# A change to a kernel

A Trainium2 kernel in raw Bass. Each change is traced through the code before it is run; then its result is given, and at the end why.

## The inputs

From the reference program:

~~~python
kernel_name = 'mk_flamingo_gated_d4_seqx_r4_8a89f1'
~~~

The reference program's inputs, by name, type and shape:

~~~text
x: float32 [8, 256, 256]
ctx_768: float32 [8, 256, 192]
mask_BxS_bk0: bool [8, 256]
g_xattn: float32 [4]
g_ffn: float32 [4]
L0_xattn_Wv: float32 [128, 256]
L0_xattn_bv: float32 [128]
L0_xattn_Wt: float32 [128, 192]
L0_xattn_bt: float32 [128]
L0_ffn_router_w: float32 [8, 256]
L0_ffn_router_b: float32 [8]
L0_ffn_w1: float32 [8, 256, 1024]
L0_ffn_b1: float32 [8, 1024]
L0_ffn_w2: float32 [8, 1024, 256]
L0_ffn_b2: float32 [8, 256]
L0_ffn_gamma: float32 [256]
L0_ffn_beta: float32 [256]
L1_xattn_Wq: float32 [256, 256]
L1_xattn_Wkv: float32 [512, 192]
L1_ffn_Wg: float32 [8, 256]
L1_ffn_W1: float32 [8, 682, 256]
L1_ffn_W2: float32 [8, 682, 256]
L1_ffn_W3: float32 [8, 256, 682]
L2_xattn_w_q: float32 [256, 1024]
L2_xattn_w_k: float32 [192, 1024]
L2_xattn_w_v: float32 [192, 1024]
L2_xattn_w_o: float32 [1024, 256]
L2_xattn_b_o: float32 [256]
L2_ffn_gate_w: float32 [8, 256]
L2_ffn_gate_bias: float32 [8]
L2_ffn_w1: float32 [8, 256, 256]
L2_ffn_w3: float32 [8, 256, 256]
L2_ffn_w2: float32 [8, 256, 256]
L2_ffn_sw1: float32 [512, 256]
L2_ffn_sw3: float32 [512, 256]
L2_ffn_sw2: float32 [256, 512]
L3_xattn_Wq: float32 [256, 256]
L3_xattn_bq: float32 [256]
L3_xattn_Wk: float32 [192, 256]
L3_xattn_bk: float32 [256]
L3_xattn_Wv: float32 [192, 256]
L3_xattn_bv: float32 [256]
L3_xattn_Wo: float32 [256, 256]
L3_xattn_bo: float32 [256]
L3_ffn_g_info: float32 [12, 2, 256]
L3_ffn_W_qkv: float32 [256, 768]
L3_ffn_W_proj: float32 [256, 256]
L3_ffn_b_proj: float32 [256]
~~~

## The kernel

This version passes the check below. Parts that the changes do not touch are left out, as marked.

~~~python
import math
from collections import defaultdict
from contextlib import ExitStack
import concourse.bass as bass
from concourse import mybir
F32 = mybir.dt.float32
U8 = mybir.dt.uint8
I32 = mybir.dt.int32
F32R = mybir.dt.float32r
ALU = mybir.AluOpType
ACT = mybir.ActivationFunctionType
AXX = mybir.AxisListType.X
RMAX = bass.bass_isa.ReduceOp.max
P = 128
B, S, D = 8, 256, 256
T = S // P
NT = B * T
DC = D // P
CTX, CK = 192, 96
NH = 16
# ... lines 21 to 23 left out
ROWS = 256
# ... lines 25 to 31 left out
NE = 8
# ... lines 33 to 38 left out
PAIRS = NH // 2
FIRST_ROOM = 5
def by_pool(h):
    return h
# ... lines 43 to 56 stand in the diff
        self.kdim = P if own else CK
        self.top = 50 if own else 48
        self.vs = 17
        self.loads = 160 if own else 96
        self.base = defaultdict(int)
        self.place, self.used = {}, [0] * ROOMS
# ... lines 63 to 82 left out
L2X = Attn("l2x", 64, 0.125)
# ... lines 84 to 87 left out
        self.name, self.f, self.ring, self.cuts, self.slots, self.shared = name, f, ring, cuts, slots, shared
# ... lines 89 to 91 left out
        self.first = NBLK if shared else 0
        self.jobs = [tuple(range(shared))] * self.first + [(shared + k,) for k in range(NE + DYN)]
        self.sets = shared + NE + DYN
# ... lines 95 to 131 left out
L1F = Mix("l1f", F1, 2, (1536, 2816), 14, 0)
L2F = Mix("l2f", F2, 5, (1024,), 14, 2)
# ... lines 134 to 149 left out
        self.k, self.per = 0, per
# ... lines 151 to 154 left out
    def link(self, ins):
        self.k += 1
        ins.then_inc(self.sem, 1)
        self.eng.wait_ge(self.sem, self.base + self.k)
def build(nc, a, out, layers=8):
    ctx = ExitStack()
    with ctx:
# ... lines 162 to 168 left out
        bank = [ctx.enter_context(nc.psum_tensor(f"bank{k}", [P, 512], F32)) for k in range(8)]
        x = sb("x", [P, NT, D])
        ident = sb("ident", [P, P])
# ... lines 172 to 174 left out
        tgx = sb("tgx", [P, 4])
# ... lines 176 to 186 left out
        wo = {s.name: sb(f"wo_{s.name}", [P, DC, D]) for s in (L3X, L3F)}
        bo = {s.name: sb(f"bo_{s.name}", [P, D]) for s in (L2X, L3X, L3F)}
# ... lines 189 to 193 left out
        EW = expert_size(F1)
# ... lines 195 to 229 left out
        ew = under("ew", [P, 2, EW])
# ... lines 231 to 257 left out
        xn = sb("xn", [P, T, D])
        xt = sb("xt", [P, DC, S])
        ct = sb("ct", [CK, 2, S])
# ... lines 261 to 265 left out
        q8 = cut(8 * S).rearrange("p (g s) -> p g s", g=8)
        qT = q8
        kT = cut(8 * S).rearrange("p (g s) -> p g s", g=8)
# ... lines 269 to 274 stand in the diff
        xtb = [xt, xt2]
        guided = 1200
        sq = [arena[:, guided + k * 512:guided + (k + 1) * 512] for k in range(2)]
# ... lines 278 to 300 left out
        tmp = scr[:, 0:D]
        z = scr[:, D:2 * D]
        nmax = sb("nmax", [P, NH + 1, T])
        esum = sb("esum", [P, NH, T])
        rec = sb("rec", [P, NH])
        recs = sb("recs", [P, T, NH])
        idle = sb("idle", [P, 3])
# ... lines 308 to 310 left out
        mhalf = sb("mhalf", [P, 2 * NH]); minus1 = sb("minus1", [P, 2 * T])
        strict = sb("strict", [P, P])
        second = sb("second", [P, NT, NE])
# ... lines 314 to 330 left out
        def xnb(b, t):
            return xn[:, t, :] if b == 0 else on[t][:, :]
        names = ("x_in", "w0_in", "w0f_in", "att_in", "consts", "tanh", "phase", "out_done", "w3_in", "w2a_in", "w2b_in",
                 "xn", "xnT", "xt", "rq", "rd", "zero")
# ... lines 335 to 342 stand in the diff
                   "w0", "w1", "w2", "w3", "w4", "wd0", "wd1", "wd2", "wd3", "wd4", "wh", "ws", "xg0", "xg1", "xg2", "xg3",
                   "ys0", "ys1", "ys2", "ys3", "tp", "xh", "xl", "a", "sil", "hid", "y", "yo", "dve")
        L2F.base.update(L1F.total)
        sm = group("sim", "q", "sq", "qc", "prod", "sums", "sqrt", "dve", "pool")
        pk = group("pk", *L1X.total, "dve", "mr", "mc", "qi", "bv", "bp")
# ... lines 348 to 353 left out
        n_phase = {"l0x": 1, "l0f": 2, "l1x": 3, "l1f": 4, "l2x": 5, "l2f": 6, "l3x": 7, "sim": 8, "l3f": 9}
        order = [["l0x"], ["l0f"], ["l1x"], ["l1f"], ["l2x"], ["l2f"], ["l3x"], ["sim", "l3f"]]
        run = [n for l in order[:layers] for n in l]
        attn = {s.name: s for s in (L2X,)}
        packs = {s.name: s for s in (L1X, L3X, L3F)}
        asked, requests = {}, 0
        for n, one in (("l0x", 1 + B), ("l0f", 1 + B), ("l1x", B), ("l1f", 1), ("l2x", B), ("l2f", 1), ("l3x", B),
                       ("sim", 2)):
            asked[n] = requests
            requests += one
        for n, m in (("l0x", l0x), ("l0f", l0f), ("sim", sm), ("l2x", ph["l2x"])):
# ... lines 365 to 371 stand in the diff
        def _(sp):
            sp.dma_start(x[:, :, :], a["x"].rearrange("b (t p) d -> p (b t) d", p=P)).then_inc(g["x_in"], 16)
            for dst, src in ((w0v[:, :, :], a["w0v"]), (w0t[:, :, :], a["w0t"]), (b0v[:, :], a["b0v"]),
# ... lines 375 to 386 stand in the diff
            contexts("l0x", l0x["ct"], l0x["vt"], 1)
            def load_set(s, w, src, free_up=None, free_down=None):
                n = w - s.shared
                if n < 0:
                    src = src[NE + w, :, :]
                elif n < NE:
                    src = src[n, :, :]
                else:
                    sp.wait_ge(mo["dy"], s.base["dy"] + 1)
                    e = sp.value_load(dyni[0:1, 0, n - NE:n - NE + 1], min_val=0, max_val=NE - 1)
                    src = src[bass.ds(e, 1), :, :].rearrange("o p w -> (o p) w")
                if free_up:
                    sp.wait_ge(mo["a"], free_up)
                for part in range(s.parts):
                    sp.dma_start(weights(ew, s, w, part), src[:, s.columns(part)]).then_inc(mo[s.loaded(w, part)[0]], 16)
                if free_down:
# ... lines 403 to 409 stand in the diff
                m, r, at = mo, rooms[s.name], s.base
                def block(k):
                    e = k - s.first
                    if e < NE:
                        return slice(e * (XROWS // ROWS), e * (XROWS // ROWS) + 1)
                    return bass.ds(sp.value_load(dyni[0:1, 1, e - NE:e - NE + 1], min_val=0, max_val=BLOCKS - 1), 1)
                def rows_for(k):
                    e = k - s.first
                    if e == 0:
                        sp.wait_ge(m["sc"], at["sc"] + 16 * 2 * NT)
                    if e == NE:
                        sp.wait_ge(m["dy"], at["dy"] + 1)
                    if e >= 4:
                        sp.wait_ge(m["tp"], at["tp"] + k - 3)
# ... lines 424 to 441 left out
            def packing(s):
# ... lines 443 to 446 left out
                def maxima(n, c):
                    b, k = s.place[f"m{c}", n]
                    sp.wait_ge(m[f"mf{b}"], at[f"mf{b}"] + k + 1)
                    for j in range(2):
                        r0 = 64 * j + s.top
                        sp.dma_start(qpack[n % 3][r0:r0 + 2, 4 * c:4 * c + 4, :].bitcast(F32),
                                     nmT[c][8 * j:8 * j + 8, :]).then_inc(m[f"nl{c}"], 16)
                def rows_of(pack, hl, j, parts, done):
                    for slot, part in enumerate(parts):
                        r0 = 64 * j + 16 * slot
                        sp.dma_start(pack[r0:r0 + 16, :, :].bitcast(F32), hl[:, part, j, :].bitcast(F32)).then_inc(done, 16)
                def masks_of(n, pack, j, row, done):
                    for t in range(T):
                        r0 = 32 * (n % 2 * T + t) + row
# ... lines 461 to 466 left out
                for n in range(-3, B):
                    ahead = 0 <= n + 2 < B
# ... lines 469 to 479 left out
                    if ahead:
# ... lines 481 to 484 left out
                        sp.wait_ge(m["ks"], at["ks"] + 2 * n + 6)
# ... lines 486 to 494 left out
            if "l1x" in run:
                packing(L1X)
            if "l1f" in run:
# ... lines 498 to 505 stand in the diff
            if "l3f" in run:
                packing(L3F)
            sp.wait_ge(g["phase"], len(run))
            sp.dma_start(out.rearrange("b (t p) d -> p (b t) d", p=P), x[:, :, :]).then_inc(g["out_done"], 16)
            sp.wait_ge(g["out_done"], 16)
        @block.gpsimd
        def _(pool):
            nc.gpsimd.memset(ident[:, :], 0.0).then_inc(g["consts"], 1)
# ... lines 514 to 520 left out
            nc.gpsimd.memset(mhalf[:, :], -0.5).then_inc(g["consts"], 1)
            nc.gpsimd.memset(minus1[:, :], -1.0).then_inc(g["consts"], 1)
# ... lines 523 to 573 left out
            def root(m, k, out_, in_, power):
                pool.wait_ge(g["rq"], m["asked"] + k)
                nc.gpsimd.tensor_tensor(out_, in_, power, ALU.pow).then_inc(g["rd"], 1)
# ... lines 577 to 610 left out
                def filled(what, n):
                    b, k = s.place[what, n]
                    pool.wait_ge(m[f"mf{b}"], at[f"mf{b}"] + k + 1)
# ... lines 614 to 692 left out
                    for sem_, jobs, pairs in (("w2b_in", 22, later2[2:4]), ("w2a_in", 23, later2[0:2])):
# ... lines 694 to 699 left out
            def gather(s, n):
                m, at = mo, s.base
                if n >= 3:
                    pool.wait_ge(m["ga"], at["ga"] + n - 2)
                for t in range(T):
                    for w in range(2):
                        nc.gpsimd.indirect_dma_start(
                            rooms[s.name].back[n % 3][:, w, t, :], None, all_rows,
                            bass.IndirectOffsetOnAxis(ap=sli[:, w, n * T + t:n * T + t + 1], axis=0))\
                            .then_inc(m[f"gt{n % 3}"], 16)
            for name in run:
# ... lines 711 to 725 left out
                elif name == "sim":
                    root(sm, 1, rstda[:, :], rstda[:, :], mhalf[:, 0:NT])
                    root(sm, 2, ss[:, 0:NH], ss[:, 0:NH], mhalf[:, 0:NH])
                    pool.wait_ge(sm["dve"], SIM_STEPS_BEFORE)
# ... lines 730 to 755 stand in the diff
        @block.vector
        def _(dve):
            V = nc.vector
            stt, ts, tt = V.scalar_tensor_tensor, V.tensor_scalar, V.tensor_tensor
            def root(m, k, ins):
                ins.then_inc(g["rq"], 1)
                dve.wait_ge(g["rd"], m["asked"] + k)
# ... lines 763 to 772 left out
            def stats_of(n):
                for t in range(T):
                    ins = V.bn_stats(bsta[:, n * T + t, :], x[:, n * T + t, :])
                return ins
# ... lines 777 to 785 left out
            def normalise(n, b):
                for t in range(T):
                    r = bass.ds(n * T + t, 1)
                    ts(xnb(b, t), x[:, n * T + t, :], mva[:, r, 0], rstda[:, r],
                       ALU.subtract, ALU.mult).then_inc(g["xn"], 1)
            def add_to_x(n, t, branch, scalar):
                return stt(x[:, n * T + t, :], branch, scalar, x[:, n * T + t, :], ALU.mult, ALU.add)
            def similarity():
# ... lines 794 to 797 left out
                def finish(n, b):
                    dve.wait_ge(l0x["rows"], n + 1)
                    for t in range(T):
                        ch.link(ts(tmp, bank[5][:, 0:S], norms[:, t:t + 1], 1.0 / COS_EPS, ALU.mult, ALU.min))
                        ch.link(tt(tmp, bank[2 + b][:, t * S:(t + 1) * S], tmp, ALU.mult))
                        ch.link(add_to_x(n, t, tmp, tgx[:, 0:1]))
                    V.memset(idle[:, 1:2], 0.0).then_inc(l0x["fin"], 1)
# ... lines 805 to 820 left out
            def feed_forward():
# ... lines 822 to 824 left out
                def step(n, b, first, last):
# ... lines 826 to 833 left out
                    V.memset(idle[:, 1:2], 0.0).then_inc(l0f["yc"], 1)
# ... lines 835 to 841 left out
                V.memset(idle[:, 0:1], 0.0).then_inc(g["phase"], 1)
            def add_rows(ch, s, n):
                m, at = mo, s.base
                dve.wait_ge(m[f"gt{n % 3}"], at[f"gt{n % 3}"] + 16 * 2 * T * (n // 3 + 1))
                for w in range(2):
                    for t in range(T):
                        r = n * T + t
                        ins = stt(x[:, r, :], rooms[s.name].back[n % 3][:, w, t, :], gw[:, w, r:r + 1], x[:, r, :],
                                  ALU.mult, ALU.add)
                    ch.link(ins)
                V.memset(idle[:, 0:1], 0.0).then_inc(m["ga"], 1)
            def attention(s, gi):
# ... lines 854 to 859 stand in the diff
                    V.memset(idle[:, 0:1], 0.0)
                    for t in range(T):
# ... lines 862 to 924 stand in the diff
                ch = Chain(dve, m["dve"], at["dve"])
                gate = (tgf if s.own else tgx)[:, gi:gi + 1]
                def made(what, n):
                    b, k = s.place[what, n]
                    dve.wait_ge(m[f"mp{b}"], at[f"mp{b}"] + k + 1)
                    return bank[FIRST_ROOM + b], m[f"mf{b}"]
                def filled(what, n):
                    b, k = s.place[what, n]
                    dve.wait_ge(m[f"mf{b}"], at[f"mf{b}"] + k + 1)
                def statistics(n):
                    for t in range(T):
                        ins = V.bn_stats(bst[:, t, :], x[:, n * T + t, :])
                    ch.link(ins)
                    for t in range(T):
                        ins = V.bn_aggr(mv[:, t, :], bst[:, t, :])
                    ch.link(ins)
                    ts(rstd[:, :], mv[:, :, 1], LN_EPS, None, ALU.add).then_inc(g["rq"], 1)
                def normal(n):
                    if n > 0:
                        made("xT", n - 1)
                    if not s.own:
                        dve.wait_ge(g["rd"], asked[s.name] + n + 1)
                    for t in range(T):
                        r = n * T + t
                        mean, scale = (mva[:, r, 0:1], rstda[:, r:r + 1]) if s.own else (mv[:, t, 0:1], rstd[:, t:t + 1])
                        ts(xn[:, t, :], x[:, r, :], mean, scale, ALU.subtract, ALU.mult).then_inc(g["xn"], 1)
                def maximum(n, h):
                    c, j, r = h // 8, h % 2, h % 8 // 2
                    dve.wait_ge(m["s"], at["s"] + n * NH + h + 1)
                    V.tensor_reduce(nmf[:, c, :, j, r], bank[h % 2][:, :].rearrange("p (t k) -> p t k", t=T),
                                    AXX, ALU.max, negate=True).then_inc(m["mx"], 1)
# ... lines 956 to 1013 left out
                def finish(n):
                    src, done = made("y", n)
                    dve.wait_ge(m["xb"], at["xb"] + n + 1)
                    rows = x[:, n * T:(n + 1) * T, :]
                    stt(rows, src[:, :].rearrange("p (t d) -> p t d", t=T), gate, rows, ALU.mult, ALU.add).then_inc(done, 1)
# ... lines 1019 to 1202 left out
            def guide():
# ... lines 1204 to 1213 left out
                def step(n, b, first, last):
# ... lines 1215 to 1218 left out
                    heads = bass.ds(n * T * NH, T * NH)
# ... lines 1220 to 1224 left out
                    V.tensor_reduce(ssq[:, heads], by_head(sq[b]), AXX, ALU.add).then_inc(sm["qc"], 1)
# ... lines 1226 to 1279 left out
        def _(act):
            A = nc.scalar.activation
            def copy(dst, src):
                return A(dst, src, ACT.Copy)
            def turned(name, n, b=0, first_bank=6):
                act.wait_ge(g["xnT"], entries(name, n) + 1)
                copy(xtb[b][:, :, :], bank[first_bank + b][:, :].rearrange("p (c s) -> p c s", c=DC))\
                    .then_inc(g["xt"], 1)
            def similarity():
                turned("l0x", 0)
                def step(n, b, first, last):
# ... lines 1291 to 1293 left out
                    for k, bias in enumerate((b0v, b0t)):
                        A(qT[:, k, :], bank[k][:, 0:S], ACT.Identity, bias=bias[:, 0:1]).then_inc(l0x["vtc"], 1)
                    for k, bias in enumerate((b0v, b0t)):
                        A(kT[:, k, :], bank[k][:, 0:S], ACT.Square, bias=bias[:, 0:1]).then_inc(l0x["vtc"], 1)
                steps(act, step)
            def feed_forward():
                turned("l0f", 0, 0, 4)
                def step(n, b, first, last):
                    for j in range(F0 // P):
                        act.wait_ge(l0f["h"], n * (F0 // P) + j + 1)
                        A(hid0[:, j, :], bank[j % 4][:, 0:S], ACT.Relu, bias=b01[:, j:j + 1]).then_inc(l0f["hc"], 1)
                    if not last:
                        turned("l0f", n + 1, 1 - b, 4)
# ... lines 1307 to 1355 stand in the diff
                    b, k = s.place[what, n]
                    act.wait_ge(m[f"mp{b}"], at[f"mp{b}"] + k + 1)
                    return bank[FIRST_ROOM + b], m[f"mf{b}"]
                def halves(t):
                    return t[:, :].rearrange("p (c s) -> p c s", c=2)
                def turned(n):
# ... lines 1362 to 1364 left out
                    copy(xt[:, :, :], halves(src)).then_inc(done, 1)
                def projected(what, n, dst, used, bias):
                    if n > 0:
                        act.wait_ge(m[used], at[used] + 2 * n)
# ... lines 1369 to 1375 left out
                def values(n):
                    src, done = made("v", n)
                    copy(v16[n % 4][:, :, :].rearrange("p t (h e) -> p t h e", h=NH)[:, :, :, 0:16],
                         src[:, :].rearrange("p (t h e) -> p t h e", t=T, h=NH)).then_inc(done, 1)
# ... lines 1380 to 1384 left out
                def gathered(n, f):
                    act.wait_ge(m["pv"], at["pv"] + n * 4 + 2 * f + 2)
                    if n > 0 and f == 0:
                        made("z1", n - 1)
                    copy(oT16[:, 2 * f:2 * f + 2, :], halves(bank[4])).then_inc(m["oc"], 1)
                def exponent(n, h):
                    i = n * NH + h
                    act.wait_ge(m["st"], at["st"] + i + 1)
                    if i >= 8:
                        act.wait_ge(m["pv"], at["pv"] + (i - 8) // 4 + 1)
                    A(pT16[i % 8][:, :], bank[2 + h % 2][:, :], ACT.Exp, scale=s.qscale).then_inc(m["e"], 1)
# ... lines 1396 to 1424 left out
                for n in range(-3, B + 1):
                    ahead = 0 <= n + 3 < B
# ... lines 1427 to 1521 left out
        def _(pe):
            mm, tr = nc.tensor.matmul, nc.tensor.transpose
# ... lines 1524 to 1568 left out
            def feed_forward():
                nj = F0 // P
                turn("l0f", 0, 0, 4)
                def step(n, b, first, last):
                    pe.wait_ge(g["xt"], entries("l0f", n) + 1)
# ... lines 1574 to 1585 left out
                    for t in range(T):
                        for j in range(nj):
                            ins = mm(bank[6 + t][:, 0:D], hid0[:, j, t * P:(t + 1) * P], w02[:, j, :],
                                     start=j == 0, stop=j == nj - 1)
                        ins.then_inc(l0f["y"], 1)
                steps(pe, step)
# ... lines 1592 to 1703 stand in the diff
                keyed = xT16 if s.own else cT16
                def room(what, n):
                    b, k = s.place[what, n]
                    if at[f"mf{b}"] + k > 0:
                        pe.wait_ge(m[f"mf{b}"], at[f"mf{b}"] + k)
                    return bank[FIRST_ROOM + b], m[f"mp{b}"]
                def filled(what, n):
                    b, k = s.place[what, n]
                    pe.wait_ge(m[f"mf{b}"], at[f"mf{b}"] + k + 1)
                def turned(n):
                    pe.wait_ge(g["xn"], entered(s.name, n) * T + T)
# ... lines 1715 to 1782 left out
                def values(n, gr):
# ... lines 1784 to 1817 left out
                def finish(n):
                    filled("w", n)
                    to, done = room("y", n)
                    for t in range(T):
                        for c in range(DC):
                            ins = mm(to[:, t * D:(t + 1) * D], onT[:, t * DC + c, :], wo[s.name][:, c, :],
                                     start=c == 0, stop=c == DC - 1)
                    ins.then_inc(done, 1)
# ... lines 1826 to 2036 left out
    shared = [(n["L2_ffn_sw1"][F2 * e:F2 * e + F2], n["L2_ffn_sw3"][F2 * e:F2 * e + F2],
               n["L2_ffn_sw2"][:, F2 * e:F2 * e + F2]) for e in range(2)]
    we2 = np.stack([per_expert(n["L2_ffn_w1"][e], n["L2_ffn_w3"][e], n["L2_ffn_w2"][e]) for e in range(NE)]
                   + [per_expert(*t) for t in shared])
# ... lines 2041 to 2073 left out
~~~

## The check

Each version is built for the chip and then run in the instruction-level simulator with its race detector on. The run must end, and the outputs must be finite and agree with the reference within bounds. A version can fail by a data race, a semaphore race, a deadlock, NaN or inf, wrong values, a read of memory that it has not written, or a refusal by the build. The simulator fills memory that was never written with NaN and refuses most reads of bytes that still belong to an earlier tile.

## Change 1, to the kernel above

~~~diff
--- before.py
+++ after.py
@@ -43,14 +43,18 @@
 class Attn:
     def __init__(self, name, d, qscale):
         self.name, self.d, self.qscale = name, d, qscale
-        self.rows, self.per = 64, P // 64
-        self.groups = NH // self.per
+        self.groups = NH // 2
         self.width = NH * d
         self.kdim, self.kt = CK, 2
-        self.qjobs = self.groups // 2
-        self.vjobs = T * self.width // 512
-        self.jobs = [j % 7 for j in range(12)]
-        self.fills = self.groups // 2
+        self.units = [("xT", "k0"), ("q0", "q1"), ("q2", "q3"), ("k1", "k2"), ("y", "y"), ("k3", "v0"), ("v1", "v2"),
+                      ("v3", None)]
+        self.place, used = {}, 0
+        for n in range(-1, B + 1):
+            for what in [u for pair in self.units for u in pair if u]:
+                at = n - 1 if what == "y" else n + 1
+                if 0 <= at < B and (what, at) not in self.place:
+                    self.place[what, at] = used
+                    used += 1
 class Packed:
     def __init__(self, name, qscale, mask=False, bias=False, clip=False, proj=False, own=False):
         self.name, self.qscale, self.mask, self.bias, self.clip, self.proj, self.own = name, qscale, mask, bias, clip, proj, own
@@ -269,6 +273,11 @@
         v = cut(T * NH * 64).rearrange("p (t n) -> p t n", t=T)
         prob = [cut(512) for _ in range(5)]
         probT = [cut(512) for _ in range(6)]
+        spare = ew[:, :, :].rearrange("p u w -> p (u w)")
+        prob.append(spare[:, 0:512])
+        qTb = [qT, spare[:, 512:512 + 8 * S].rearrange("p (g s) -> p g s", g=8)]
+        kTb = [kT, spare[:, 512 + 8 * S:512 + 16 * S].rearrange("p (g s) -> p g s", g=8)]
+        vb = [v, spare[:, 512 + 16 * S:512 + 16 * S + T * NH * 64].rearrange("p (t n) -> p t n", t=T)]
         oTs = cut(8 * S).rearrange("p (g s) -> p g s", g=8)
         on = [sb(f"on{t}", [P, D]) for t in range(T)]
         xt2 = arena[:, ARENA - DC * S:ARENA].rearrange("p (c s) -> p c s", c=DC)
@@ -335,8 +344,7 @@
         g = {n: sem(n) for n in names}
         def group(p, *ns):
             return {n: sem(f"{p}_{n}") for n in ns}
-        ph = {"l2x": group("l2x", "ct", "q", "k", "v", "qc", "kc", "vc", "s", "mx", "e", "pT", "pTc", "pv", "oc", "dve",
-                           "y", "yr", "pn", "psum")}
+        ph = {"l2x": group("l2x", "ct", "mp", "mf", "s", "mx", "e", "pT", "pTc", "pv", "oc", "dve", "pn", "psum")}
         l0x = group("l0x", "fin", "ct", "vt", "vtc", "dots", "dg", "rows", "dve")
         l0f = group("l0f", "yc", "h", "hc", "y", "dve")
         mo = group("mo", "lg", "gd", "gx", "rk", "mk", "sl", "dy", "sc", "gt0", "gt1", "gt2", "ga",
@@ -365,7 +373,7 @@
             m["asked"] = asked[n]
         mixes = {s.name: s for s in (L1F, L2F)}
         def entries(name, n):
-            return n + sum(B for k in n_phase if n_phase[k] < n_phase[name] and k not in packs)
+            return n + sum(B for k in n_phase if n_phase[k] < n_phase[name] and k not in packs and k != "l2x")
         def entered(name, n):
             return n + (n_phase[name] - 1) * B
         @block.sync
@@ -375,12 +383,10 @@
                              (b0t[:, :], a["b0t"]), (gates_x[:, :], a["g_xattn"].partition_broadcast(P)),
                              (gates_f[:, :], a["g_ffn"].partition_broadcast(P))):
                 sp.dma_start(dst, src).then_inc(g["w0_in"], 16)
-            def contexts(name, sem_in, sem_used, per, sets=None):
+            def contexts(name, sem_in, sem_used, per):
                 if n_phase[name] > 1:
                     sp.wait_ge(g["phase"], n_phase[name] - 1)
                 sp.dma_start(ct[:, :, :], a["ctxT"][0, :, :, :]).then_inc(sem_in, 16)
-                if sets:
-                    first_experts(sets, a["we2"])
                 with sp.Fori(1, B) as n:
                     sp.wait_ge(sem_used, n * per)
                     sp.dma_start(ct[:, :, :], a["ctxT"][n, :, :, :]).then_inc(sem_in, 16)
@@ -403,7 +409,7 @@
                     sp.wait_ge(mo["y"], free_down)
                 sp.dma_start(set_of(ew, s, w)[:, s.up:], src[:, s.up:]).then_inc(mo[s.down_loaded(w)[0]], 16)
             def first_experts(s, src):
-                sp.wait_ge(g["phase"], n_phase[s.name] - 1 - (1 if s.shared else 0))
+                sp.wait_ge(g["phase"], n_phase[s.name] - 1)
                 for w in range(s.ring):
                     load_set(s, w, src)
             def experts(s, src):
@@ -498,8 +504,14 @@
                 first_experts(L1F, a["we1"])
                 experts(L1F, a["we1"])
             if "l2x" in run:
-                contexts("l2x", ph["l2x"]["ct"], ph["l2x"]["v"], L2X.vjobs, L2F if "l2f" in run else None)
+                m = ph["l2x"]
+                sp.wait_ge(g["phase"], n_phase["l2x"] - 1)
+                for n in range(B):
+                    if n > 0:
+                        sp.wait_ge(m["mp"], L2X.place["v3", n - 1] + 1)
+                    sp.dma_start(ct[:, :, :], a["ctxT"][n, :, :, :]).then_inc(m["ct"], 16)
             if "l2f" in run:
+                first_experts(L2F, a["we2"])
                 experts(L2F, a["we2"])
             if "l3x" in run:
                 packing(L3X)
@@ -730,26 +742,28 @@
                     nc.gpsimd.partition_all_reduce(ss[:, 2:4], ss[:, 0:2], P, RMAX).then_inc(sm["pool"], 1)
                 else:
                     m = ph[name]
-                    def normalise(n, ahead):
+                    def normalise(i):
+                        pool.wait_ge(m["e"], 2 * i + 2)
+                        p = i % PAIRS
+                        sums = esum[:, 2 * p:2 * p + 2, :]
+                        nc.gpsimd.tensor_tensor(sums, sums, minus1[:, :].rearrange("p (h t) -> p h t", t=T), ALU.pow)\
+                            .then_inc(m["psum"], 1)
+                        pool.wait_ge(m["psum"], i + 1)
+                        for j in range(2):
+                            p3 = prob[(2 * i + j) % 6].rearrange("p (t k) -> p t k", t=T)
+                            nc.gpsimd.tensor_tensor(p3, p3, esum[:, 2 * p + j, :].rearrange("p (t o) -> p t o", o=1)
+                                                    .broadcast_to([P, T, S]), ALU.mult).then_inc(m["pn"], 1)
+                    for n in range(3):
+                        gather(L1F, n)
+                    for n in range(2):
+                        root(m, n + 1, rstd[:, :], rstd[:, :], mhalf[:, 0:T])
+                    for n in range(B):
                         for p in range(PAIRS):
-                            pool.wait_ge(m["e"], n * NH + 2 * p + 2)
-                            sums = esum[:, 2 * p:2 * p + 2, :]
-                            nc.gpsimd.tensor_tensor(sums, sums, minus1[:, :].rearrange("p (h t) -> p h t", t=T), ALU.pow)\
-                                .then_inc(m["psum"], 1)
-                            pool.wait_ge(m["psum"], n * PAIRS + p + 1)
-                            for h in (2 * p, 2 * p + 1):
-                                p3 = prob[h % 5].rearrange("p (t k) -> p t k", t=T)
-                                nc.gpsimd.tensor_tensor(p3, p3, esum[:, h, :].rearrange("p (t o) -> p t o", o=1)
-                                                        .broadcast_to([P, T, S]), ALU.mult).then_inc(m["pn"], 1)
-                            if p == 0 and ahead:
-                                root(m, n + 2, rstd[:, :], rstd[:, :], mhalf[:, 0:T])
-                    gather(L1F, 0)
-                    gather(L1F, 1)
-                    root(m, 1, rstd[:, :], rstd[:, :], mhalf[:, 0:T])
-                    for n in range(B):
-                        normalise(n, n < B - 1)
-                        if n + 2 < B:
-                            gather(L1F, n + 2)
+                            normalise(n * PAIRS + p)
+                            if p == 5 and n + 2 < B:
+                                root(m, n + 3, rstd[:, :], rstd[:, :], mhalf[:, 0:T])
+                        if n + 3 < B:
+                            gather(L1F, n + 3)
                     pool.wait_ge(mo["ga"], L1F.base["ga"] + B)
                     for dst, src in later:
                         pool.dma_start(dst, src).then_inc(g["w3_in"], 16)
@@ -854,6 +868,7 @@
                 m = ph[s.name]
                 ch = Chain(dve, m["dve"])
                 def statistics(n):
+                    add_rows(ch, L1F, n)
                     for t in range(T):
                         ins = V.bn_stats(bst[:, t, :], x[:, n * T + t, :])
                     ch.link(ins)
@@ -862,63 +877,61 @@
                         ins = V.bn_aggr(mv[:, t, :], bst[:, t, :])
                     ch.link(ins)
                     ts(rstd[:, :], mv[:, :, 1], LN_EPS, None, ALU.add).then_inc(g["rq"], 1)
-                def front(n):
+                def normal(n):
                     dve.wait_ge(g["rd"], m["asked"] + n + 1)
-                    dve.wait_ge(g["xnT"], entries(s.name, n))
+                    if n > 0:
+                        dve.wait_ge(m["mp"], s.place["xT", n - 1] + 1)
                     for t in range(T):
                         ts(xn[:, t, :], x[:, n * T + t, :], mv[:, t, 0:1], rstd[:, t:t + 1],
                            ALU.subtract, ALU.mult).then_inc(g["xn"], 1)
-                def projected(n):
-                    for j in range(s.qjobs):
-                        dve.wait_ge(m["q"], n * s.qjobs + j + 1)
-                        src = bank[s.jobs[j]][:, :].rearrange("p (k s) -> p k s", k=2)
-                        ts(qT[:, 2 * j:2 * j + 2, :], src, s.qscale, None, ALU.mult).then_inc(m["qc"], 1)
-                def maximum(n, h):
-                    dve.wait_ge(m["s"], n * NH + h + 1)
-                    V.tensor_reduce(nmax[:, h, :], bank[h % 3][:, :].rearrange("p (t k) -> p t k", t=T),
+                def evict(what, n):
+                    dve.wait_ge(m["mp"], s.place[what, n] + 1)
+                    if what == "y":
+                        for t in range(T):
+                            ch.link(tt(tmp, bank[7][:, t * S:(t + 1) * S], bo[s.name][:, :], ALU.add))
+                            ins = add_to_x(n, t, tmp, tgx[:, gi:gi + 1])
+                            if t < T - 1:
+                                ch.link(ins)
+                        ins.then_inc(m["mf"], 1)
+                        dve.wait_ge(m["mf"], s.place[what, n] + 1)
+                    else:
+                        j = int(what[1])
+                        ts(qTb[n % 2][:, 2 * j:2 * j + 2, :], bank[7][:, :].rearrange("p (k s) -> p k s", k=2), s.qscale, None,
+                           ALU.mult).then_inc(m["mf"], 1)
+                def maximum(i, j):
+                    h = 2 * i + j
+                    dve.wait_ge(m["s"], h + 1)
+                    V.tensor_reduce(nmax[:, h % NH, :], bank[h % 3][:, :].rearrange("p (t k) -> p t k", t=T),
                                     AXX, ALU.max, negate=True).then_inc(m["mx"], 1)
-                def turned_weights(n, k):
-                    dve.wait_ge(m["pT"], n * NH + k + 1)
+                def turned_weights(k):
+                    dve.wait_ge(m["pT"], k + 1)
                     if k >= 6:
-                        dve.wait_ge(m["pv"], n * s.groups + (k - 6) // s.per + 1)
+                        dve.wait_ge(m["pv"], (k - 6) // 2 + 1)
                     V.tensor_copy(probT[k % 6][:, :], bank[3 + k % 2][:, :]).then_inc(m["pTc"], 1)
-                def heads(n, ahead):
-                    for p in range(1, PAIRS + 2):
-                        for h in (2 * p, 2 * p + 1):
-                            if p < PAIRS:
-                                maximum(n, h)
-                        for h in (2 * p, 2 * p + 1):
-                            if p >= 2:
-                                turned_weights(n, h - 4)
-                        if p == 2 and ahead:
-                            add_rows(ch, L1F, n + 1)
-                            statistics(n + 1)
-                        if n == B - 1 and 2 <= p < 2 + (B - 1):
-                            stats_of(p - 2)
-                        if p == 4 and ahead:
-                            front(n + 1)
-                def finish(n):
-                    for t in range(T):
-                        dve.wait_ge(m["y"], n * T + T)
-                        ch.link(tt(tmp, bank[7][:, t * S:(t + 1) * S], bo[s.name][:, :], ALU.add))
-                        if t == T - 1:
-                            V.memset(idle[:, 1:2], 0.0).then_inc(m["yr"], 1)
-                        ch.link(add_to_x(n, t, tmp, tgx[:, gi:gi + 1]))
-                V.memset(idle[:, 2:3], 0.0).then_inc(m["yr"], 1)
-                add_rows(ch, L1F, 0)
                 statistics(0)
-                front(0)
-                projected(0)
-                for h in range(2):
-                    maximum(0, h)
-                for n in range(B - 1):
-                    heads(n, True)
-                    projected(n + 1)
-                    for h in range(2):
-                        maximum(n + 1, h)
-                    finish(n)
-                heads(B - 1, False)
-                finish(B - 1)
+                normal(0)
+                statistics(1)
+                normal(1)
+                for n in range(-1, B + 1):
+                    for p in range(PAIRS):
+                        i = n * PAIRS + p
+                        first, second = [(u, n - 1 if u == "y" else n + 1) for u in s.units[p]]
+                        if 0 <= n < B:
+                            maximum(i, 0)
+                            maximum(i, 1)
+                        if first in s.place and first[0][0] == "q":
+                            evict(*first)
+                        if 2 <= i < 2 + B * PAIRS:
+                            turned_weights(2 * i - 4)
+                            turned_weights(2 * i - 3)
+                        if second in s.place and second[0][0] in "qy":
+                            evict(*second)
+                        if p == 4 and 0 <= n and n + 2 < B:
+                            statistics(n + 2)
+                        if p == 6 and 0 <= n and n + 2 < B:
+                            normal(n + 2)
+                        if n == B - 1 and p > 0:
+                            stats_of(p - 1)
                 V.memset(idle[:, 0:1], 0.0).then_inc(g["phase"], 1)
             def packing(s, gi):
                 m, at = pk, s.base
@@ -1307,49 +1320,47 @@
                 steps(act, step)
             def attention(s):
                 m = ph[s.name]
-                def front(n):
-                    act.wait_ge(g["xnT"], entries(s.name, n) + 1)
-                    copy(xt[:, :, :], bank[7][:, :].rearrange("p (c s) -> p c s", c=DC)).then_inc(g["xt"], 1)
-                def projected(n):
-                    for j in range(s.qjobs):
-                        act.wait_ge(m["k"], n * s.qjobs + j + 1)
-                        copy(kT[:, 2 * j:2 * j + 2, :],
-                             bank[s.jobs[s.qjobs + j]][:, :].rearrange("p (k s) -> p k s", k=2)).then_inc(m["kc"], 1)
-                    for j in range(s.vjobs):
-                        act.wait_ge(m["v"], n * s.vjobs + j + 1)
-                        copy(v[:, j // 2, (j % 2) * 512:(j % 2 + 1) * 512], bank[s.jobs[2 * s.qjobs + j]][:, :])\
-                            .then_inc(m["vc"], 1)
-                def gathered(n, f):
-                    act.wait_ge(m["pv"], n * s.groups + 2 * f + 2)
-                    copy(oTs[:, 2 * f:2 * f + 2, :], bank[5 + f % 2][:, :].rearrange("p (k s) -> p k s", k=2))\
+                def evict(what, n):
+                    act.wait_ge(m["mp"], s.place[what, n] + 1)
+                    halves = bank[7][:, :].rearrange("p (k s) -> p k s", k=2)
+                    if what == "xT":
+                        ins = copy(xt[:, :, :], halves)
+                    elif what[0] == "k":
+                        j = int(what[1])
+                        ins = copy(kTb[n % 2][:, 2 * j:2 * j + 2, :], halves)
+                    else:
+                        j = int(what[1])
+                        ins = copy(vb[n % 2][:, j // 2, (j % 2) * 512:(j % 2 + 1) * 512], bank[7][:, :])
+                    ins.then_inc(m["mf"], 1)
+                def exponent(h):
+                    act.wait_ge(m["mx"], h + 1)
+                    if h >= 6:
+                        act.wait_ge(m["pT"], h - 5)
+                    if h >= NH:
+                        act.wait_ge(m["pn"], h - NH + 1)
+                    for t in range(T):
+                        ins = A(prob[h % 6][:, t * S:(t + 1) * S], bank[h % 3][:, t * S:(t + 1) * S], ACT.Exp,
+                                bias=nmax[:, h % NH, t:t + 1], accum_out=esum[:, h % NH, t:t + 1])
+                    ins.then_inc(m["e"], 1)
+                def gathered(f):
+                    act.wait_ge(m["pv"], 2 * f + 2)
+                    if f % 4 == 0 and f >= 4:
+                        act.wait_ge(m["mp"], s.place["y", f // 4 - 1] + 1)
+                    copy(oTs[:, 2 * (f % 4):2 * (f % 4) + 2, :], bank[5 + f % 2][:, :].rearrange("p (k s) -> p k s", k=2))\
                         .then_inc(m["oc"], 1)
-                def exponent(n, h):
-                    act.wait_ge(m["mx"], n * NH + h + 1)
-                    if h >= 5:
-                        act.wait_ge(m["pT"], n * NH + h - 4)
-                    for t in range(T):
-                        ins = A(prob[h % 5][:, t * S:(t + 1) * S], bank[h % 3][:, t * S:(t + 1) * S], ACT.Exp,
-                                bias=nmax[:, h, t:t + 1], accum_out=esum[:, h, t:t + 1])
-                    ins.then_inc(m["e"], 1)
-                def heads(n):
-                    for p in range(1, PAIRS + 4):
-                        for h in (2 * p, 2 * p + 1):
-                            if p < PAIRS:
-                                exponent(n, h)
-                        if p == 5 and n < B - 1:
-                            front(n + 1)
-                        if p >= 5 and p % 2 == 1:
-                            gathered(n, (p - 5) // 2)
-                front(0)
-                projected(0)
-                for h in range(2):
-                    exponent(0, h)
-                for n in range(B - 1):
-                    heads(n)
-                    projected(n + 1)
-                    for h in range(2):
-                        exponent(n + 1, h)
-                heads(B - 1)
+                for n in range(-1, B + 1):
+                    for p in range(PAIRS):
+                        i = n * PAIRS + p
+                        first, second = [(u, n - 1 if u == "y" else n + 1) for u in s.units[p]]
+                        if first in s.place and first[0][0] in "xkv":
+                            evict(*first)
+                        if 0 <= n < B:
+                            exponent(2 * i)
+                            exponent(2 * i + 1)
+                        if i >= 5 and i % 2 == 1 and (i - 5) // 2 < 4 * B:
+                            gathered((i - 5) // 2)
+                        if second in s.place and second[0][0] in "xkv":
+                            evict(*second)
             def packing(s):
                 m, at = pk, s.base
                 def made(what, n):
@@ -1592,112 +1603,97 @@
             def attention(s):
                 m = ph[s.name]
                 w_q, w_k, w_v = wq[s.name], wk[s.name], wv[s.name]
-                def front(n):
-                    pe.wait_ge(g["xn"], entered(s.name, n) * T + T)
-                    for t in range(T):
-                        for c in range(DC):
-                            ins = tr(bank[7][:, c * S + t * P:c * S + (t + 1) * P], xn[:, t, c * P:(c + 1) * P],
-                                     ident[:, :])
-                    ins.then_inc(g["xnT"], 1)
-                def project(n):
-                    pe.wait_ge(g["xt"], entries(s.name, n) + 1)
-                    pe.wait_ge(m["ct"], n * 16 + 16)
-                    for w, what, kt_, of, mk in ((w_q, "q", DC, xt, 0), (w_k, "k", s.kt, ct, 1)):
-                        for j in range(s.qjobs):
-                            job = mk * s.qjobs + j
-                            if job >= 7:
-                                pe.wait_ge(m["qc"], n * s.qjobs + job - 6)
-                            for k in range(2):
-                                gr = 2 * j + k
-                                dst = bank[s.jobs[job]][:, k * S:(k + 1) * S]
-                                for c in range(kt_):
-                                    ins = mm(dst, w[:, c, gr * P:(gr + 1) * P], of[:, c, :], start=c == 0, stop=c == kt_ - 1)
-                            ins.then_inc(m[what], 1)
-                    if n == 0:
-                        pe.wait_ge(g["w2b_in"], 16 * 2)
-                    for j in range(s.vjobs):
-                        job = 2 * s.qjobs + j
-                        if job - 7 < s.qjobs:
-                            pe.wait_ge(m["qc"], n * s.qjobs + job - 6)
-                        else:
-                            pe.wait_ge(m["kc"], n * s.qjobs + job - 6 - s.qjobs)
-                        t, c0 = j // 2, (j % 2) * 512
+                def filled(what, n):
+                    pe.wait_ge(m["mf"], s.place[what, n] + 1)
+                def unit(what, n, t=None):
+                    k = s.place[what, n]
+                    if k > 0 and not t:
+                        pe.wait_ge(m["mf"], k)
+                    if what == "xT":
+                        pe.wait_ge(g["xn"], entered(s.name, n) * T + T)
+                        for u in range(T):
+                            for c in range(DC):
+                                ins = tr(bank[7][:, c * S + u * P:c * S + (u + 1) * P], xn[:, u, c * P:(c + 1) * P], ident[:, :])
+                    elif what == "y":
+                        if t == 0:
+                            pe.wait_ge(m["oc"], 4 * n + 4)
+                        for c in range(s.groups):
+                            ins = mm(bank[7][:, t * S:(t + 1) * S], oTs[:, c, t * P:(t + 1) * P], wo[s.name][:, c, :],
+                                     start=c == 0, stop=c == s.groups - 1)
+                    elif what[0] == "v":
+                        j = int(what[1])
+                        u, c0 = j // 2, (j % 2) * 512
+                        if n == 0 and j == 0:
+                            pe.wait_ge(g["w2b_in"], 16 * 2)
                         for c in range(s.kt):
-                            ins = mm(bank[s.jobs[job]][:, :], ct[:, c, t * P:(t + 1) * P], w_v[:, c, c0:c0 + 512],
+                            ins = mm(bank[7][:, :], ct[:, c, u * P:(u + 1) * P], w_v[:, c, c0:c0 + 512],
                                      start=c == 0, stop=c == s.kt - 1)
-                        ins.then_inc(m["v"], 1)
+                    else:
+                        j = int(what[1])
+                        w, of, kt_ = (w_q, xt, DC) if what[0] == "q" else (w_k, ct, s.kt)
+                        if what[0] == "q":
+                            filled("xT", n)
+                        elif j == 0:
+                            pe.wait_ge(m["ct"], n * 16 + 16)
+                        for k2 in range(2):
+                            gr = 2 * j + k2
+                            for c in range(kt_):
+                                ins = mm(bank[7][:, k2 * S:(k2 + 1) * S], w[:, c, gr * P:(gr + 1) * P], of[:, c, :],
+                                         start=c == 0, stop=c == kt_ - 1)
+                    if what != "y" or t == T - 1:
+                        ins.then_inc(m["mp"], 1)
                 def scores(n, p):
-                    if p >= 1:
-                        pe.wait_ge(m["e"], n * NH + 2 * p - 1)
+                    i = n * PAIRS + p
+                    if i >= 1:
+                        pe.wait_ge(m["e"], 2 * i - 1)
+                    if p == 0:
+                        filled("v3", n)
                     for t in range(T):
                         for j in range(2):
                             r0 = 64 * j
-                            ins = mm(bank[(2 * p + j) % 3][:, t * S:(t + 1) * S], qT[r0:r0 + 64, p, t * P:(t + 1) * P],
-                                     kT[r0:r0 + 64, p, :], start=True, stop=True)
+                            ins = mm(bank[(2 * i + j) % 3][:, t * S:(t + 1) * S], qTb[n % 2][r0:r0 + 64, p, t * P:(t + 1) * P],
+                                     kTb[n % 2][r0:r0 + 64, p, :], start=True, stop=True)
                             if t == T - 1:
                                 ins.then_inc(m["s"], 1)
-                def turn_probs(n, k):
-                    pe.wait_ge(m["pn"], n * NH + k + 1)
-                    if k == 0:
-                        pe.wait_ge(m["yr"], n + 1)
+                def turn_probs(k):
+                    pe.wait_ge(m["pn"], k + 1)
                     if k >= 2:
-                        pe.wait_ge(m["pTc"], n * NH + k - 1)
+                        pe.wait_ge(m["pTc"], k - 1)
                     for kt in range(T):
                         for t in range(T):
                             c0 = (kt * T + t) * P
                             ins = tr(bank[3 + k % 2][:, c0:c0 + P],
-                                     prob[k % 5][:, t * S + kt * P:t * S + (kt + 1) * P], ident[:, :])
+                                     prob[k % 6][:, t * S + kt * P:t * S + (kt + 1) * P], ident[:, :])
                     ins.then_inc(m["pT"], 1)
-                def values(n, gr):
-                    pe.wait_ge(m["pTc"], n * NH + (gr + 1) * s.per)
-                    if gr == 0:
-                        pe.wait_ge(m["vc"], (n + 1) * s.vjobs)
-                    if gr >= 4 and gr % 2 == 0:
-                        pe.wait_ge(m["oc"], n * s.fills + gr // 2 - 1)
+                def values(i):
+                    n, gr = i // PAIRS, i % PAIRS
+                    pe.wait_ge(m["pTc"], 2 * i + 2)
+                    if i >= 4 and i % 2 == 0:
+                        pe.wait_ge(m["oc"], i // 2 - 1)
                     for kt in range(T):
-                        for j in range(s.per):
-                            h = gr * s.per + j
-                            r0 = j * s.rows
-                            ins = mm(bank[5 + gr // 2 % 2][r0:r0 + s.d, gr % 2 * S:(gr % 2 + 1) * S],
-                                     v[:, kt, h * s.d:(h + 1) * s.d], probT[h % 6][:, kt * S:(kt + 1) * S],
+                        for j in range(2):
+                            h, r0 = 2 * gr + j, 64 * j
+                            ins = mm(bank[5 + i // 2 % 2][r0:r0 + s.d, i % 2 * S:(i % 2 + 1) * S],
+                                     vb[n % 2][:, kt, h * s.d:(h + 1) * s.d], probT[(2 * i + j) % 6][:, kt * S:(kt + 1) * S],
                                      start=kt == 0, stop=kt == T - 1)
                     ins.then_inc(m["pv"], 1)
-                def first_heads(n):
-                    pe.wait_ge(m["qc"], (n + 1) * s.qjobs)
-                    pe.wait_ge(m["kc"], (n + 1) * s.qjobs)
-                    pe.wait_ge(m["vc"], (n + 1) * s.vjobs)
-                    scores(n, 0)
-                def heads(n, ahead):
-                    for p in range(1, PAIRS + 3):
-                        if p < PAIRS:
-                            scores(n, p)
-                        if 0 <= p - 2 < PAIRS:
-                            turn_probs(n, 2 * p - 4)
-                            turn_probs(n, 2 * p - 3)
-                        if p == 4 and ahead:
-                            front(n + 1)
-                        if 0 <= p - 3 < PAIRS:
-                            values(n, p - 3)
-                def finish(n):
-                    pe.wait_ge(m["oc"], (n + 1) * s.fills)
-                    for t in range(T):
-                        for c in range(s.groups):
-                            ins = mm(bank[7][:, t * S:(t + 1) * S], oTs[:, c, t * P:(t + 1) * P],
-                                     wo[s.name][:, c, :], start=c == 0, stop=c == s.groups - 1)
-                        ins.then_inc(m["y"], 1)
                 pe.wait_ge(g["phase"], n_phase[s.name] - 1)
                 pe.wait_ge(g["w2a_in"], 16 * 2)
-                front(0)
-                project(0)
-                first_heads(0)
-                for n in range(B - 1):
-                    heads(n, True)
-                    pe.wait_ge(m["oc"], (n + 1) * s.fills)
-                    project(n + 1)
-                    first_heads(n + 1)
-                    finish(n)
-                heads(B - 1, False)
-                finish(B - 1)
+                for n in range(-1, B + 1):
+                    for p in range(PAIRS):
+                        i = n * PAIRS + p
+                        first, second = [(u, n - 1 if u == "y" else n + 1) for u in s.units[p]]
+                        if 0 <= n < B:
+                            scores(n, p)
+                        if first in s.place:
+                            unit(*first, 0 if first[0] == "y" else None)
+                        if 2 <= i < 2 + B * PAIRS:
+                            turn_probs(2 * i - 4)
+                            turn_probs(2 * i - 3)
+                        if second in s.place:
+                            unit(*second, 1 if second[0] == "y" else None)
+                        if 3 <= i < 3 + B * PAIRS:
+                            values(i - 3)
             def packing(s):
                 m, at = pk, s.base
                 w_q, w_k, w_v = w16[s.name]
~~~

### Trace

1. Hunks in order.
- `Attn`: drops `rows`, `per`, `qjobs`, `vjobs`, `jobs`, `fills`; adds `units` and `place`.
- Buffers: `spare` over `ew` gives a sixth `prob` slot and second copies of q, k, v.
- Semaphores: the l2x group gets `mp`, `mf`; `q`, `k`, `v`, `qc`, `kc`, `vc`, `y`, `yr` go.
- `entries` skips l2x.
- SP: `contexts` loses `sets`; L2F's first weights now wait for the end of l2x; `ct` loads wait on `mp`.
- Pool: three gathers and two roots up front, running head numbers, `% 6`.
- DVE, ACT, PE: entry n's heads run beside entry n+1's projections and entry n-1's output, all through bank 7.

2. Numbering. At n=-1: xT0=0, k0=1, q0..q3=2..5, k1=6, k2=7, k3=8, v0..v3=9..12; `y` would be entry -2 and is skipped. At n=0 the same for entry 1, 13..25. At n=1: xT2=26, k2 of entry 2 is 33, y0=34, k3=35, v3=39. At n=8 only y7. The total is 13*8+8 = 112. The doubled `"y"` is stopped by `not in self.place`; `(None, n+1)` is never in `place`, so `second[0][0]` is not reached.

3. Can `mf`, raised by both DVE and ACT, be met by the wrong increment? Unit k starts after `pe.wait_ge(m["mf"], k)`, and its evictor waits `mp >= k+1`. Only one eviction is therefore outstanding. For `y`, t=1 skips the wait, but t=0 took it, no other unit lies between them, and `mp` rises only at `t == T - 1`. Every unit has exactly one evictor: q and y on DVE, x, k, v on ACT. DVE skips `y` as first and takes it as second. The hand-off is serial, and bank 7 has one user at a time.

4. Does `spare` fit? It needs 512 + 4096 + 2048 = 6656 floats. EW's formula is not printed. L1F's cut at 2816 reads as the up part, and F1 = 682 makes the down part 6 blocks of 256 floats, hence EW about 4352, so about 8704 in all. That is an inference, with about 2000 floats to spare.

5. Who else touches `ew` during l2x? Before, L2F's sets were loaded there at the start of l2x; now `sp.wait_ge(g["phase"], n_phase[s.name] - 1)` is phase 5, raised by DVE after y7. y7 waits `oc >= 32`, hence all `pv`, `pTc`, `pn`, so every reader of `spare` is finished. At the start, PE waits phase 4, and the writes of q, k, v, prob follow PE's `mp` or `s`. The tensors under `ew` are in omitted lines; the removed L2F loads already had to survive l2x in it.

6. Double buffers. `qTb[(n+1)%2]` is written at n, p=1; its old readers are scores of entry n-1, earlier on PE than that unit, and the Trainium skill's TensorE page says matmuls complete in program order. `vb[(n+1)%2]` is first written at p=5; its last old reader is values(8n-1) at step 8n+2. scores(n,0) waits `filled("v3", n)`, the last of entry n's thirteen. `xt` is rewritten after all q units of the previous entry. `ct` reloads after v3 of entry n-1, and k0 waits `n * 16 + 16`; k0 is also the first reader of it.

7. The pipeline at step i, in the middle: n=1, p=4, i=12.
- PE: scores wait e>=23; banks 0 and 1 (24%3, 25%3) last held heads 21 and 22, both within e>=23.
- y0's first half: k=34 waits mf>=34, that is k2 of entry 2, evicted by ACT at p=3 second; `oc >= 4` needs gathered(3) at i=11, p=3, before it on ACT.
- turn_probs(20), (21) wait pn 21, 22, given by Pool's normalise(10), and pTc 19, 20 from DVE's previous step.
- DVE: maximum, then weights 20, 21, then y0, then statistics(3).
- values(9) waits pTc>=20.
No wait points to a later step.

8. p=5 and p=6: ACT's k3 eviction waits PE, which waits DVE's y eviction at p=4. gathered((13-5)/2=4) waits pv>=10, values(9), PE's previous step, and `mp` past y0. Pool's root(n+3) after normalise(8n+5) needs rq from DVE p=4 and e from ACT p=5; DVE asks for rd only at p=6. No cycle is found.

9. Startup. statistics(0), normal(0), statistics(1), normal(1): the last waits mp>=1, which PE's xT0 gives at n=-1. Pool has roots 1 and 2 queued after gathers 0..2, which wait for nothing since n<3. `rstd` and `mv` of entry 1 are written after normal(0), behind the `ch.link` waits of statistics(1).

10. Tail. n=8: turn_probs to i=65 (heads up to 127), values to i=66 (63), gathered to i=67 (31), y7 at p=4, i=68, with oc>=32. DVE's last weights are at i=65. All counts meet.

11. Softmax slots. exponent(h) writes `prob[h%6]` after pT>=h-5, head h-6 turned. `esum[h%NH]` is rewritten after pn>=h-15, head h-16 scaled, which follows its pow. `nmax[h%NH]` is rewritten once s is seen, whose scores waited for e far past h-16. `probT[k%6]` waits pv past (k-6)//2. Banks 5 and 6: i=4 waits oc>=1, gathered(0). No slot is reused early.

12. Removed waits: `yr` kept projection banks 3 and 4 from the transposes; projections now use bank 7 alone, so it is not needed. `xnT` and `xt` get no increments in l2x, and `entries` drops l2x for both; `xn` still gets T per entry, so `entered` stands.

13. DVE's y path: tt linked, add linked, the second add raises `mf` and is waited for, so `tmp` and `x` are settled. stats_of(p-1) at n=7 reads entries 0..6; entry 6 at p=7, after y6 at p=4. Gathers: `gt{n%3}` gets 4 DMAs of 16, gather(n+3) waits ga>=n+1, after DVE waited for that slot's full count.

14. Operands: `q` is read from `bank[7]` with one PSUM input; Pool touches only SBUF. The dtype of `ew` is set without a third argument, as `x` is; `under` itself is left out.

15. Weighing: no fault found. The riskiest access is the use of `ew` for prob, q, k, v; the line that closes it is `sp.wait_ge(g["phase"], n_phase[s.name] - 1)`, with the size resting on unseen `expert_size`. The forecast is that the version should pass.

Verdict before the run: it passes the check (chance of passing: 82 in 100).

### Result

The version passed the check. It also gave the right result on a Trainium2 chip.

## Why change 1 passed

A near version failed with a data race:

~~~text
RaceCondition: Single-core race (core 0)
READ(x) without proper synchronization with prior op WRITE(x) which is DVE instruction #1360, but this READ is only synchronized with DVE instructions through #1359.
Prior Instruction I-7238 : DVE TensorScalarPtr wait:S[l2x_dve]>=56 out=[dt.float32@x_set+3840:[[4096, 128], [1, 256]]] in=[dt.float32@scr_set:[[1024, 128], [1, 256]], dt.float32@tgx_set+2:[[4, 128], [1, 1]], dt.float32@x_set+3840:[[4096, 128], [1, 256]]] op0=AluOpType.mult reverse0=False op1=AluOpType.add reverse1=False apply_transpose=False is_tensor_scalar_addr=False is_scalar_tensor_tensor=True is_tensor_tensor_scan=False negate_second_output=False  update:S[l2x_mf]++1
[cut]
~~~

From that version to this one:

~~~diff
--- before.py
+++ after.py
@@ -374,5 +374,5 @@
         mixes = {s.name: s for s in (L1F, L2F)}
         def entries(name, n):
-            return n + sum(B for k in n_phase if n_phase[k] < n_phase[name] and k not in packs)
+            return n + sum(B for k in n_phase if n_phase[k] < n_phase[name] and k not in packs and k != "l2x")
         def entered(name, n):
             return n + (n_phase[name] - 1) * B
@@ -894,4 +894,5 @@
                                 ch.link(ins)
                         ins.then_inc(m["mf"], 1)
+                        dve.wait_ge(m["mf"], s.place[what, n] + 1)
                     else:
                         j = int(what[1])
~~~

The easiest place to break was the end of `evict("y", n)` on DVE. Its second residual add is not passed to `ch.link`; it does `ins.then_inc(m["mf"], 1)` instead, so nothing in the chain waits for it. `dve.wait_ge(m["mf"], s.place[what, n] + 1)` makes DVE wait for its own write.

The near version lacks that line. It also lacks `and k != "l2x"` in `entries`; in the printed code that only raises the counts of `xnT` and `xt` waits, so it cannot remove an order between two DVE instructions, and the message does not report it. Its message names a write of `x_set+3840` with `update:S[l2x_mf]++1`: 3840/256 = 15, so n = 7, t = 1, the last add of y7. The write's wait, `l2x_dve>=56`, is the whole chain: 8 × 4 links from `statistics` plus 8 × 3 from y. The later read is ordered only through #1359, likely the linked bias add. The reader's identity is cut; it is likely a DVE read of entry 7 in the next phase, since the in-phase `stats_of` calls stop at entry 6.

The rule comes from the message, and the Trainium skill's VectorE page agrees: DRAIN does not make a same-engine read-after-write safe, and a semaphore does. The old `finish` linked both adds.

The other risk, bank 7 shared by two evictors, is closed by `pe.wait_ge(m["mf"], k)`: one unit is outstanding at a time.

The trace in hindsight. Step 13 decided it: "the second add raises `mf` and is waited for". That is exactly the near version's missing line, though step 13 did not say what would read entry 7 of `x` next. Step 3 closed the shared semaphore and bank 7.

Step 12 is false about `yr`. The old `finish` raised it after DVE's last read of bank 7, and `turn_probs` waited for it before `front(n + 1)` wrote bank 7 again, so it guarded bank 7. Banks 3 and 4 were covered by the `qc`, `kc` and `vc` waits in `first_heads`. Dropping `yr` is safe because each unit in bank 7 now waits at `pe.wait_ge(m["mf"], k)`. The recounts hold: 112 units, y0 = 34, 128 heads turned by i = 65, `oc` 32 before y7.

Step 4 rested on a guess: `expert_size` is not printed, and EW = 4352 is inferred. Steps 5 and 14 rested on the left-out `under` and its neighbours. The pass settles that the `spare` views were accepted and caused no reported conflict; it does not confirm the size.

To carry over. When a change moves a DVE instruction's completion from a linked chain to a semaphore meant for another engine, check that DVE itself still waits for that write before its own later reads of those bytes, the last loop trip included.
